# Rolling the conditional repeat passes into a nested register loop with run-time row offsets

A Trainium2 kernel in raw Bass, reviewed for correctness before it was run.

## The reference

~~~python
import numpy as np
import jax
import jax.numpy as jnp
def _softmax(x, axis=-1):
    return jax.nn.softmax(x, axis=axis)
def _gelu(x):
    return jax.nn.gelu(x, approximate=True)
def _silu(x):
    return jax.nn.silu(x)
def _sigmoid(x):
    return jax.nn.sigmoid(x)
def _layernorm(x, axis=-1, eps=1e-05):
    m = jnp.mean(x, axis=axis, keepdims=True)
    v = jnp.var(x, axis=axis, keepdims=True)
    return (x - m) / jnp.sqrt(v + eps)
def _scatter_add(tgt, idx, src, axis=0):
    return tgt.at[idx].add(src)
def _segment_sum(src, seg, n):
    return jax.ops.segment_sum(src, seg, n)
kernel_name = 'mk_prb_d1_jaxref_r8_68d156'
def setup_inputs(seed: int=0):
    np.random.seed(seed)
    _w = jnp.asarray
    def _L0_attn_setup():
        import jax, jax.numpy as jnp
        import numpy as np
        EPS = 1e-06
        def rms(z):
            return z / jnp.sqrt(jnp.mean(z * z, axis=-1, keepdims=True) + EPS)
        def polar_orthogonal(W, iters=12):
            X = W / (jnp.linalg.norm(W) + 1e-08)
            def body(X, _):
                Xn = 1.5 * X - 0.5 * (X @ X.T @ X)
                return (Xn, None)
            X, _ = jax.lax.scan(body, X, None, length=iters)
            return X
        def _reference_tuple_inner(x, Wq, Wv, Wc, identity, W_lh, W_rh):
            B, T, C = x.shape
            O_lh = polar_orthogonal(W_lh)
            O_rh = polar_orthogonal(W_rh)
            q = jnp.einsum('btc,dc->btd', x, Wq)
            v = jnp.einsum('btc,dc->btd', x, Wv)
            def step(h, q_t):
                h_new = rms(h @ O_lh.T + q_t @ O_rh.T)
                return (h_new, h_new)
            h0 = jnp.broadcast_to(identity, (B, C))
            _, qs = jax.lax.scan(step, h0, jnp.swapaxes(q, 0, 1))
            qs = jnp.swapaxes(qs, 0, 1)
            Y = jnp.einsum('btc,dc->btd', qs * v, Wc)
            return (Y, qs)
        key = jax.random.key(seed)
        ks = jax.random.split(key, 8)
        B, T, C = (4, 512, 128)
        s = 1.0 / np.sqrt(C)
        x = jax.random.normal(ks[0], (B, T, C), dtype=jnp.float32)
        Wq = jax.random.normal(ks[1], (C, C), dtype=jnp.float32) * s
        Wv = jax.random.normal(ks[2], (C, C), dtype=jnp.float32) * s
        Wc = jax.random.normal(ks[3], (C, C), dtype=jnp.float32) * s
        identity = jax.random.uniform(ks[4], (C,), dtype=jnp.float32)
        W_lh = jax.random.normal(ks[5], (C, C), dtype=jnp.float32) * s
        W_rh = jax.random.normal(ks[6], (C, C), dtype=jnp.float32) * s
        return {'x': x, 'Wq': Wq, 'Wv': Wv, 'Wc': Wc, 'identity': identity, 'W_lh': W_lh, 'W_rh': W_rh}
    _L0_attn_in = _L0_attn_setup()
    def _L0_ffn_setup():
        import jax, jax.numpy as jnp
        import numpy as np
        INPUT_SIZE = 128
        OUTPUT_SIZE = 128
        key = jax.random.key(seed)
        kx, kt, kp, ktn, kpn = jax.random.split(key, 5)
        x = jax.random.normal(kx, (8, 256, INPUT_SIZE), dtype=jnp.float32)
        theta = jax.random.normal(kt, (INPUT_SIZE, OUTPUT_SIZE), dtype=jnp.float32) * 0.02
        phi = jax.random.normal(kp, (INPUT_SIZE, OUTPUT_SIZE), dtype=jnp.float32) * 0.02
        theta_noise = jax.random.normal(ktn, (INPUT_SIZE, OUTPUT_SIZE), dtype=jnp.float32) * 0.01
        phi_noise = jax.random.normal(kpn, (INPUT_SIZE, OUTPUT_SIZE), dtype=jnp.float32) * 0.01
        return {'x': x, 'theta': theta, 'phi': phi, 'theta_noise': theta_noise, 'phi_noise': phi_noise}
    _L0_ffn_in = _L0_ffn_setup()
    _d = {'L0_attn_x': _L0_attn_in['x'], 'L0_attn_Wq': _L0_attn_in['Wq'], 'L0_attn_Wv': _L0_attn_in['Wv'], 'L0_attn_Wc': _L0_attn_in['Wc'], 'L0_attn_identity': _L0_attn_in['identity'], 'L0_attn_W_lh': _L0_attn_in['W_lh'], 'L0_attn_W_rh': _L0_attn_in['W_rh'], 'L0_ffn_theta': _L0_ffn_in['theta'], 'L0_ffn_phi': _L0_ffn_in['phi'], 'L0_ffn_theta_noise': _L0_ffn_in['theta_noise'], 'L0_ffn_phi_noise': _L0_ffn_in['phi_noise']}
    _x0 = _d['L0_attn_x']
    _d['L0_attn_x'] = jax.random.normal(jax.random.fold_in(jax.random.key(seed), 1), (8, 512, 128), dtype=_x0.dtype)
    del _x0
    return _d
def reference(L0_attn_x, L0_attn_Wq, L0_attn_Wv, L0_attn_Wc, L0_attn_identity, L0_attn_W_lh, L0_attn_W_rh, L0_ffn_theta, L0_ffn_phi, L0_ffn_theta_noise, L0_ffn_phi_noise):
    def _L0_attn_ref(x, Wq, Wv, Wc, identity, W_lh, W_rh):
        import jax, jax.numpy as jnp
        import numpy as np
        EPS = 1e-06
        def rms(z):
            return z / jnp.sqrt(jnp.mean(z * z, axis=-1, keepdims=True) + EPS)
        def polar_orthogonal(W, iters=12):
            X = W / (jnp.linalg.norm(W) + 1e-08)
            def body(X, _):
                Xn = 1.5 * X - 0.5 * (X @ X.T @ X)
                return (Xn, None)
            X, _ = jax.lax.scan(body, X, None, length=iters)
            return X
        def _reference_tuple_inner(x, Wq, Wv, Wc, identity, W_lh, W_rh):
            B, T, C = x.shape
            O_lh = polar_orthogonal(W_lh)
            O_rh = polar_orthogonal(W_rh)
            q = jnp.einsum('btc,dc->btd', x, Wq)
            v = jnp.einsum('btc,dc->btd', x, Wv)
            def step(h, q_t):
                h_new = rms(h @ O_lh.T + q_t @ O_rh.T)
                return (h_new, h_new)
            h0 = jnp.broadcast_to(identity, (B, C))
            _, qs = jax.lax.scan(step, h0, jnp.swapaxes(q, 0, 1))
            qs = jnp.swapaxes(qs, 0, 1)
            Y = jnp.einsum('btc,dc->btd', qs * v, Wc)
            return (Y, qs)
        return _reference_tuple_inner(x, Wq, Wv, Wc, identity, W_lh, W_rh)[0]
    def _L0_ffn_ref(x, theta, phi, theta_noise, phi_noise):
        import jax, jax.numpy as jnp
        import numpy as np
        INPUT_SIZE = 128
        OUTPUT_SIZE = 128
        real = jnp.einsum('bti,io->bto', x, jnp.cos(theta + theta_noise))
        imag = jnp.einsum('bti,io->bto', x, jnp.sin(phi + phi_noise))
        return jnp.sqrt(real * real + imag * imag)
    x = L0_attn_x
    xn = _layernorm(x, axis=-1)
    x = x + _L0_attn_ref(xn, L0_attn_Wq, L0_attn_Wv, L0_attn_Wc, L0_attn_identity, L0_attn_W_lh, L0_attn_W_rh) + _L0_ffn_ref(xn, L0_ffn_theta, L0_ffn_phi, L0_ffn_theta_noise, L0_ffn_phi_noise)
    return x
_drawn_inputs = setup_inputs
def setup_inputs(seed=0):
    import zlib
    import numpy as np
    out = dict(_drawn_inputs(seed))
    spreads = {}
    factors = {'L0_attn_identity': 4.661, 'L0_ffn_theta': 8.0, 'L0_ffn_theta_noise': 8.0}
    for name, (base, spread) in spreads.items():
        noise = np.random.default_rng([zlib.crc32(name.encode()), seed]).standard_normal(out[name].shape)
        drawn = base * np.exp(spread * noise) if base else spread * noise
        out[name] = jnp.asarray(drawn.astype(out[name].dtype))
    for name, factor in factors.items():
        out[name] = (out[name] * factor).astype(out[name].dtype)
    return out
~~~

## The kernel before

This version passed the check below.

Parts that the change does not touch are left out, as marked.

~~~python
from contextlib import ExitStack
import math
import concourse.bass as bass
from concourse import mybir
ALU = mybir.AluOpType
ACT = mybir.ActivationFunctionType
F32 = mybir.dt.float32
BF16 = mybir.dt.bfloat16
I32 = mybir.dt.int32
LN_EPS = 1e-5
RMS_EPS = 1e-6
NORM_EPS = 1e-8
POLAR_ITERS = 12
STEPS = 32
START = 4
TERMS = 8
DECAY = 0.72
START_WEIGHT = 0.36
TOL = 2e-5
TWO_PI_A = 6.28125
TWO_PI_B = 0.0019350051879882812
TWO_PI_C = 2.0 * math.pi - TWO_PI_A - TWO_PI_B
ROUND = 12582912.0
SIN_MAX = 3.1415925
def bass_layer(nc, x, Wq, Wv, Wc, identity, W_lh, W_rh, theta, phi, theta_noise, phi_noise, out):
    B, T, C = x.shape
    P = C
    NCHUNK = T // STEPS
    BANK = 512
    BT = BANK // P
    BATCHES = STEPS // BT
    STORES = (4, 8, 12, 16, 20, 24, 28, 30, 32)
    assert P == 128 and B * NCHUNK == P and START % 2 == 0
    E = P + 1
    PITCH = P + 2
    EPS_COL = math.sqrt(RMS_EPS * C)
    MOVES = [(j, p) for p in range(2) for j in range(0 if p else START, STEPS, 2)]
    LAST = len(MOVES)
    GUESSES = LAST - STEPS // 2
    HOPS = [j % STEPS for j in range(START - TERMS, START, 2)]
    OWN = START // 2
    ORDER = (7, 0, 1, 2, 3, 4, 5, 6)
# ... lines 43 to 48 left out
    CHECK = bounds_before(LAST)
    PAIRS = [*range(START // 2, STEPS // 2), *range(START // 2)]
    def uz(j):
        return (j // 2) * 3 + (2 if j % 2 else 0)
    def turn_of(j):
        return ORDER.index(j // BT) + 1
    PAIRS_A = {**{m: (m + 1,) for m in range(9)}, 9: (10, 11), **{m: (m + 2,) for m in range(10, 14)}}
    TILES_A = {0: 3, 2: 4, 4: 5, 6: 6, 8: 7}
    FFN_A = {7: 0, 8: 1, 11: 2, **{m: m - 11 for m in range(GUESSES, GUESSES + 13)}}
    V_A = {1: (0,), 3: (3,), 7: (7,), 13: (13, 14, 15)}
    V_B = {1: 1, 2: 2, 4: 4, 5: 5, 6: 6, 8: 8, 9: 9, 10: 10, 11: 11, 12: 12}
    V_COPIED = {1: (0,), 3: (1,), 5: (2,), 7: (3,), 9: (4,), 11: (5,), 13: (6, 7)}
    SD_AT = {0: 6, 3: 7}
    assert GUESSES == 14
    ctx = ExitStack()
    with ctx:
        def sb(name, shape, dt=F32):
            return ctx.enter_context(nc.sbuf_tensor(name, shape, dt))
        def sem(name):
            return ctx.enter_context(nc.semaphore(name))
        bank = [ctx.enter_context(nc.psum_tensor(f"bank{i}", [P, BANK], F32)) for i in range(8)]
        X = sb("X", [P, STEPS, C])
        XN = sb("XN", [P, STEPS, C])
        XF = sb("XF", [P, STEPS, C])
        OUT = sb("OUT", [P, STEPS, C])
        XNT = sb("XNT", [P, STEPS * P])
        VT = sb("VT", [P, STEPS * P])
        UZ = sb("UZ", [P, STEPS // 2 * 3, PITCH])
        W = sb("W", [P, PITCH])
        WMID = sb("WMID", [P, PITCH])
        WT = [sb(f"WT{i}", [P, P]) for i in range(2)]
        WTM = [sb(f"WTM{i}", [P, P]) for i in range(2)]
        EDGE = [sb(f"EDGE{i}", [P, B, NCHUNK]) for i in range(2)]
        HOPE = sb("HOPE", [P, B, NCHUNK])
        SUM = [sb(f"SUM{i}", [P, P]) for i in range(2)]
        DIAG = sb("DIAG", [P, P])
        SQE = sb("SQE", [P, PITCH])
        SQM = sb("SQM", [P, PITCH])
        SSE = sb("SSE", [P, 2])
        SSM = sb("SSM", [P, 1])
        RT = sb("RT", [P, STEPS])
        RINV = sb("RINV", [P, STEPS])
        EINV = sb("EINV", [P, 1])
        EINV2 = sb("EINV2", [P, 1])
        REND = sb("REND", [P, 1])
        RSTART = sb("RSTART", [P, 1])
        SHIFTED = sb("SHIFTED", [P, P])
        E0COL = sb("E0COL", [P, 1])
        PV = sb("PV", [P, 4, P])
        DIFF = sb("DIFF", [P, P])
        DIFF2 = sb("DIFF2", [P, P])
        SIZE2 = sb("SIZE2", [P, P])
        MINUS_TOL2 = sb("MINUS_TOL2", [P, 1])
        SAMES = sb("SAMES", [1, P])
        SAME = sb("SAME", [1, 1])
        FLAG = sb("FLAG", [1, 2], I32)
        STATS = sb("STATS", [P, STEPS, 6])
        MV = sb("MV", [P, STEPS, 2])
        SD = sb("SD", [P, STEPS])
        RSTD = sb("RSTD", [P, STEPS])
        WQ = sb("WQ", [P, P])
        WV = sb("WV", [P, P])
        WC = sb("WC", [P, P])
        WVT = sb("WVT", [P, P])
        WCT = sb("WCT", [P, P])
        MNT = sb("MNT", [P, 2, P])
        MNTD = sb("MNTD", [P, P])
        M = sb("M", [P, P])
        O2T = sb("O2T", [P, P])
        OL = sb("OL", [P, P])
        WP = [sb(f"WP{m}", [P, P]) for m in range(2)]
        PX = [sb(f"PX{m}", [P, P]) for m in range(2)]
        PXT = [[sb(f"PXT{m}_{par}", [P, P]) for m in range(2)] for par in range(2)]
        PP = [sb(f"PP{m}", [P, P]) for m in range(2)]
        SSW = sb("SSW", [P, 2])
        NRM = sb("NRM", [P, 2])
        NRE = sb("NRE", [P, 2])
        NRI = sb("NRI", [P, 2])
        NRH = sb("NRH", [P, 2])
        ROOT_OF_ONE = sb("ROOT_OF_ONE", [P, 2])
        H0 = sb("H0", [P, 1])
        IDENT = sb("IDENT", [P, P])
        IDENT15 = sb("IDENT15", [P, P])
        ONES = sb("ONES", [P, P])
        ONES16 = sb("ONES16", [P, P], BF16)
        EPS_LN = sb("EPS_LN", [P, 1])
        ANG = sb("ANG", [P, 2, P])
        NOISE = sb("NOISE", [P, 2, P])
        TURN = sb("TURN", [P, 2, P])
        CS = sb("CS", [P, 2 * P])
        FSQ = sb("FSQ", [P, 2, 2, 2 * P])
        FS = sb("FS", [P, 2, 2, P])
        FR = sb("FR", [P, 2, 2, P])
        x_view = x.rearrange("b (k j) c -> (b k) j c", j=STEPS)
        out_view = out.rearrange("b (k j) c -> (b k) j c", j=STEPS)
        names = """wp_loaded w_loaded h0_loaded ang_loaded ones_ready consts_ready ident_ready id15_ready
            polar_ss polar_tot polar_nrm polar_inv polar_nre polar_half wp_transposed w_transposed wt_copied
            gram_done pp_done next_done nextt_done px_copied ol_done ol_copied
            stats_done mv_done sd_done rstd_done xn_done xt_done xt_copied
            mt_done mt_copied m_done m_copied o2_done o2_copied nt_done nt_copied ntd_copied
            hop_done hop_copied rows_done uz_done uz_copied v_done v_copied
            ang_sum turn_a turn_b turn_c turn_d cs_done
            ffn_done ffn_sq ffn_sum ffn_root xf_done h0_placed edge_init eps_ready
            shift_placed e0_placed size2_done tol_ready
            pv_done y_done rinv_done out_done diff_done diff2_done same_tot same_row flag_ready stored
            redo_y redo_w redo_ss redo_r redo_t redo_wt redo_pv redo_yo redo_rinv redo_out redo_diag redo_end
            redo_h edges""".split()
        S = {n: sem(n) for n in names}
        x_loaded = [sem(f"x_loaded{b}") for b in range(BATCHES)]
        pxt_copied = [sem(f"pxt_copied{m}") for m in range(2)]
        w_ready, ss_ready, r_ready = sem("w_ready"), sem("ss_ready"), sem("r_ready")
        t_done, wt_ready = sem("t_done"), sem("wt_ready")
        y1_done, y2_done, pre_ready = sem("y1_done"), sem("y2_done"), sem("pre_ready")
        mid_ready, ssm_ready, rm_ready = sem("mid_ready"), sem("ssm_ready"), sem("rm_ready")
        tm_done, wtm_ready = sem("tm_done"), sem("wtm_ready")
        einv_ready, diag_ready = sem("einv_ready"), sem("diag_ready")
        rend_ready, shifted, start_ready = sem("rend_ready"), sem("shifted"), sem("start_ready")
        OT = PXT[POLAR_ITERS % 2]
        GRAM, NEXT, NEXTT, PRE = bank[0:2], bank[2:4], bank[4:6], bank[6:8]
        YB, PB, TB = bank[0:3]
        FB, FILL, PJ = bank[5], bank[5], bank[6:8]
        HB, XB = bank[4:6], [*bank[6:8], bank[6], *([bank[3]] * 5)]
        VB = [*([bank[4]] * 7), bank[3]]
        ROWS = TB[:, 0:P]
        TM, SHIFT_OUT = bank[3][:, 0:P], bank[5][:, P:P + 1]
        OUT_BANKS = [bank[i][:, 0:P] for i in (4, 6, 7)]
        def split(ap):
            return ap.rearrange("p (b k) -> p b k", b=B)
        def edge_new(buf):
            return buf[:, :, 1:NCHUNK]
        def edge(buf):
            return buf[:, :, :].rearrange("p b k -> p (b k)")
        def ends(ap):
            return split(ap)[:, :, 0:NCHUNK - 1]
        def tile(j):
            return slice(j * P, (j + 1) * P)
        def stationary(s):
# ... lines 186 to 190 left out
        def _(sp):
# ... lines 192 to 196 left out
                        sp.dma_start(dst[:, :], src).then_inc(S["w_loaded"], 16)
            for first, last in zip((0, *STORES), STORES):
                sp.wait_ge(S["out_done"], last)
                sp.dma_start(out_view[:, first:last, :], OUT[:, first:last, :]).then_inc(S["stored"], 16)
            sp.wait_ge(S["stored"], 16 * len(STORES))
            sp.wait_ge(S["flag_ready"], 1)
            more = sp.value_load(FLAG[0:1, 0:1], min_val=0, max_val=1)
            with sp.If(more > 0):
                sp.wait_ge(S["redo_out"], (NCHUNK - 1) * STEPS)
                sp.dma_start(out_view, OUT[:, :, :]).then_inc(S["stored"], 16)
                sp.wait_ge(S["stored"], 16 * (len(STORES) + 1))
            sp.end_ifs()
        def further_passes(eng, starts, one_step):
            eng.wait_ge(S["flag_ready"], 1)
            more = eng.value_load(FLAG[0:1, 0:1], min_val=0, max_val=1)
            with eng.If(more > 0):
                starts()
                with eng.Fori(1, NCHUNK) as p:
                    for j in range(STEPS):
                        one_step(p, j)
            eng.end_ifs()
        def redone(p, j):
            return p * STEPS + (j - STEPS)
        @block.gpsimd
        def _(pool):
            pool.memset(IDENT[:, :], 0.0).then_inc(S["ident_ready"], 1)
            pool.wait_ge(S["ident_ready"], 1)
            pool.affine_select(out=IDENT[:, :], in_=IDENT[:, :], compare_op=ALU.not_equal, fill=1.0, base=0,
                               pattern=[[-1, P]], channel_multiplier=1).then_inc(S["ident_ready"], 1)
            for src, dst in ((theta, ANG[:, 0, :]), (phi, ANG[:, 1, :]),
                             (theta_noise, NOISE[:, 0, :]), (phi_noise, NOISE[:, 1, :])):
                pool.dma_start(dst, src).then_inc(S["ang_loaded"], 16)
            pool.dma_start(H0[:, :], identity.rearrange("(c a) -> c a", a=1)).then_inc(S["h0_loaded"], 16)
            pool.wait_ge(S["ang_loaded"], 4 * 16)
            pool.tensor_tensor(ANG[:, :, :], ANG[:, :, :], NOISE[:, :, :], ALU.add).then_inc(S["ang_sum"], 1)
            pool.wait_ge(S["ang_sum"], 1)
            pool.tensor_scalar(ANG[:, 0, :], ANG[:, 0, :], math.pi / 2, None, ALU.add).then_inc(S["ang_sum"], 1)
            pool.wait_ge(S["ang_sum"], 2)
            pool.tensor_scalar(TURN[:, :, :], ANG[:, :, :], 0.5 / math.pi, ROUND, ALU.mult,
                               ALU.add).then_inc(S["turn_a"], 1)
            pool.wait_ge(S["turn_a"], 1)
            pool.tensor_scalar(TURN[:, :, :], TURN[:, :, :], ROUND, None, ALU.subtract).then_inc(S["turn_b"], 1)
            def rows_normalised(i):
                pool.wait_ge(S["rstd_done"], i + 1)
                for t in range(ORDER[i] * BT, (ORDER[i] + 1) * BT):
                    pool.tensor_scalar(XN[:, t, :], X[:, t, :], MV[:, t, 0:1], RSTD[:, t:t + 1],
                                       ALU.subtract, ALU.mult).then_inc(S["xn_done"], 1)
            def ffn_sum(f):
                pool.wait_ge(S["ffn_sq"], f + 1)
                if f >= 2:
                    pool.wait_ge(S["ffn_root"], f - 1)
                pool.tensor_tensor(FS[:, f % 2, :, :], FSQ[:, f % 2, :, 0:P], FSQ[:, f % 2, :, P:2 * P],
                                   ALU.add).then_inc(S["ffn_sum"], 1)
            def ffn_added(f):
                pool.wait_ge(S["ffn_root"], f + 1)
                pool.tensor_tensor(XF[:, 2 * f:2 * f + 2, :], X[:, 2 * f:2 * f + 2, :], FR[:, f % 2, :, :],
                                   ALU.add).then_inc(S["xf_done"], 1)
            for i in range(BATCHES):
                rows_normalised(i)
# ... lines 256 to 261 left out
            pool.tensor_tensor(SIZE2[:, :], edge(EDGE[(CHECK + 1) % 2]), edge(EDGE[(CHECK + 1) % 2]),
                               ALU.mult).then_inc(S["size2_done"], 1)
            for j in range(STEPS):
                m = GUESSES + j // 2
                pool.wait_ge(S["v_copied"], j // BT + 1)
                if j % 2:
                    pool.wait_ge(wt_ready, m + 2)
                    wt = WT[(m + 1) % 2]
                else:
                    pool.wait_ge(wtm_ready, j // 2 + 1)
                    wt = WTM[m % 2]
                if j >= 4:
                    pool.wait_ge(S["y_done"], j - 3)
                pool.tensor_tensor(PV[:, j % 4, :], VT[:, tile(j)], wt[:, :], ALU.mult).then_inc(S["pv_done"], 1)
                if j % 2 and m - 2 in FFN_A:
                    ffn_added(FFN_A[m - 2])
                if j % 2 and m in FFN_A:
                    ffn_sum(FFN_A[m])
            def again(p, j):
                pool.wait_ge(S["redo_wt"], redone(p, j) + 1)
                pool.tensor_tensor(PV[:, 0, :], VT[:, tile(j)], WT[0][:, :], ALU.mult).then_inc(S["redo_pv"], 1)
            further_passes(pool, lambda: None, again)
        @block.scalar
        def _(act):
            act.dma_start(WP[1][:, :], W_rh).then_inc(S["wp_loaded"], 16)
            act.wait_ge(S["ones_ready"], 1)
            act.activation(ROOT_OF_ONE[:, 0:1], ONES[:, 0:1], ACT.Sqrt)
            act.wait_ge(S["polar_tot"], 1)
            act.activation(NRM[:, :], PRE[0][:, 0:2], ACT.Sqrt).then_inc(S["polar_nrm"], 1)
            act.wait_ge(S["wp_transposed"], 1)
            for m in range(2):
                act.copy(PXT[0][m][:, :], PRE[1][:, m * P:(m + 1) * P]).then_inc(pxt_copied[m], 1)
            def deviations(i):
                b = ORDER[i]
# ... lines 296 to 302 left out
            for it in range(POLAR_ITERS - 1):
                if it == 0:
                    act.wait_ge(S["polar_inv"], 1)
                    for m in range(2):
                        act.wait_ge(S["next_done"], m + 1)
                        act.activation(PX[m][:, :], NEXT[m][:, 0:P], ACT.Identity,
                                       scale=NRI[:, m:m + 1]).then_inc(S["px_copied"], 1)
                    for m in range(2):
                        act.wait_ge(S["nextt_done"], m + 1)
                        act.activation(PXT[1][m][:, :], NEXTT[m][:, 0:P], ACT.Identity,
                                       scale=NRI[:, m:m + 1]).then_inc(pxt_copied[m], 1)
                else:
                    for m in range(2):
# ... lines 316 to 339 left out
            def root_of_state(s):
                act.wait_ge(ss_ready, s + 1)
                if not ends_pass(s) or s == LAST:
                    j = step_of(s)
                    act.activation(RT[:, j:j + 1], SSE[:, s % 2:s % 2 + 1], ACT.Sqrt,
                                   scale=1.0 / C).then_inc(r_ready, 1)
                    return
                e = bounds_before(s)
                act.wait_ge(einv_ready, e + 1)
                act.activation(REND[:, :], SSE[:, s % 2:s % 2 + 1], ACT.Sqrt,
                               scale=EINV2[:, 0:1]).then_inc(rend_ready, 1)
                act.wait_ge(S["e0_placed"], 1)
                act.wait_ge(shifted, e + 1)
                act.activation(RSTART[:, :], SHIFT_OUT, ACT.Identity,
                               bias=E0COL[:, 0:1]).then_inc(r_ready, 1)
            def norm_of_state(s):
                if s == 0:
                    act.wait_ge(S["rows_done"], 1)
                    act.activation(SQE[:, 0:P], ROWS, ACT.Square,
                                   accum_out=SSE[:, 0:1]).then_inc(ss_ready, 1)
                else:
                    act.wait_ge(w_ready, s)
                    act.activation(SQE[:, 0:E], W[:, 0:E], ACT.Square,
                                   accum_out=SSE[:, s % 2:s % 2 + 1]).then_inc(ss_ready, 1)
                root_of_state(s)
            def pair_copied(i):
# ... lines 366 to 370 left out
            def v_copied(b):
                act.wait_ge(S["v_done"], 2 * b + 2)
                act.copy(VT[:, b * BANK:(b + 1) * BANK], VB[b][:, :]).then_inc(S["v_copied"], 1)
            def ffn_squared(f):
                act.wait_ge(S["ffn_done"], f + 1)
# ... lines 376 to 379 left out
            def ffn_root(f):
                act.wait_ge(S["ffn_sum"], f + 1)
                if f >= 2:
                    act.wait_ge(S["xf_done"], f - 1)
                act.activation(FR[:, f % 2, :, :], FS[:, f % 2, :, :], ACT.Sqrt).then_inc(S["ffn_root"], 1)
            norm_of_state(0)
            for m in range(LAST):
# ... lines 387 to 389 left out
                else:
                    act.wait_ge(mid_ready, m + 1)
                    act.activation(SQM[:, 0:E], WMID[:, 0:E], ACT.Square, accum_out=SSM[:, 0:1]).then_inc(ssm_ready, 1)
                    act.wait_ge(ssm_ready, m + 1)
                act.activation(RT[:, j:j + 1], SSM[:, 0:1], ACT.Sqrt, scale=1.0 / C).then_inc(rm_ready, 1)
                if m - 2 in FFN_A:
                    ffn_root(FFN_A[m - 2])
                norm_of_state(m + 1)
                if m in TILES_A:
                    xt_copied(TILES_A[m])
                for i in PAIRS_A.get(m, ()):
                    pair_copied(i)
                if m in FFN_A:
                    ffn_squared(FFN_A[m])
                for b in V_COPIED.get(m, ()):
                    v_copied(b)
                if m in SD_AT:
                    deviations(SD_AT[m])
            def again(p, j):
                act.wait_ge(S["redo_w"], redone(p, j) + 1)
                act.activation(SQE[:, 0:E], W[:, 0:E], ACT.Square, accum_out=SSE[:, 0:1]).then_inc(S["redo_ss"], 1)
                act.wait_ge(S["redo_ss"], redone(p, j) + 1)
                act.activation(RT[:, j:j + 1], SSE[:, 0:1], ACT.Sqrt, scale=1.0 / C).then_inc(S["redo_r"], 1)
            further_passes(act, lambda: None, again)
        @block.vector
        def _(dve):
            dve.memset(ONES[:, :], 1.0).then_inc(S["ones_ready"], 1)
            dve.memset(ONES16[:, :], 1.0).then_inc(S["ones_ready"], 1)
            dve.memset(EPS_LN[:, :], LN_EPS).then_inc(S["consts_ready"], 1)
            dve.memset(MINUS_TOL2[:, :], -TOL * TOL).then_inc(S["tol_ready"], 1)
            for b in (YB, PB):
                dve.memset(b[:, P:E], 0.0).then_inc(S["eps_ready"], 1)
            dve.memset(UZ[:, :, P:E], EPS_COL).then_inc(S["eps_ready"], 1)
            for buf in (*EDGE, HOPE):
                dve.memset(buf[:, :, 0:1], 0.0).then_inc(S["edge_init"], 1)
            dve.wait_ge(S["ident_ready"], 2)
            dve.tensor_scalar(IDENT15[:, :], IDENT[:, :], 1.5, None, ALU.mult).then_inc(S["id15_ready"], 1)
            dve.wait_ge(S["wp_loaded"], 2 * 16)
            for m in range(2):
# ... lines 429 to 431 left out
            dve.wait_ge(S["polar_nrm"], 1)
            dve.tensor_scalar(NRE[:, :], NRM[:, :], NORM_EPS, None, ALU.add).then_inc(S["polar_nre"], 1)
            dve.wait_ge(S["polar_nre"], 1)
            dve.reciprocal(NRI[:, :], NRE[:, :]).then_inc(S["polar_inv"], 1)
            dve.wait_ge(S["polar_inv"], 1)
            dve.scalar_tensor_tensor(out=NRH[:, :], in0=NRI[:, :], scalar=-0.5, in1=NRI[:, :], op0=ALU.mult,
                                     op1=ALU.mult).then_inc(S["polar_half"], 1)
            def turns_off(n, part):
                dve.wait_ge(S["turn_b"], 1)
                if n:
                    dve.wait_ge(S["turn_c"], n)
                dve.scalar_tensor_tensor(out=ANG[:, :, :], in0=TURN[:, :, :], scalar=-part, in1=ANG[:, :, :],
                                         op0=ALU.mult, op1=ALU.add).then_inc(S["turn_c"], 1)
            def angles_clipped():
                dve.wait_ge(S["turn_c"], 3)
                dve.tensor_scalar(ANG[:, :, :], ANG[:, :, :], SIN_MAX, -SIN_MAX, ALU.min,
                                  ALU.max).then_inc(S["turn_d"], 1)
            def place_h0():
                dve.wait_ge(S["h0_loaded"], 16)
                dve.wait_ge(S["edge_init"], 3)
                for i in range(2):
                    dve.tensor_scalar(EDGE[i][:, :, 0:1], EDGE[i][:, :, 0:1], H0[:, 0:1], None,
                                      ALU.add).then_inc(S["h0_placed"], 1)
                dve.tensor_scalar(HOPE[:, :, 0:1], HOPE[:, :, 0:1], H0[:, 0:1], START_WEIGHT,
                                  ALU.add, ALU.mult).then_inc(S["h0_placed"], 1)
            def place_shift():
                dve.memset(SHIFTED[:, :], 0.0).then_inc(S["shift_placed"], 1)
                dve.wait_ge(S["shift_placed"], 1)
                dve.tensor_copy(split(SHIFTED[:, :])[:, :, 1:NCHUNK],
                                ends(IDENT[:, :])).then_inc(S["shift_placed"], 1)
            def place_e0():
                dve.tensor_reduce(E0COL[:, :], split(IDENT[:, :])[:, :, 0], mybir.AxisListType.X,
                                  ALU.add).then_inc(S["e0_placed"], 1)
            def row_stats(i, part):
                b = ORDER[i]
# ... lines 467 to 481 left out
            for it in range(POLAR_ITERS):
                for m in range(2):
# ... lines 484 to 486 left out
                    dve.scalar_tensor_tensor(out=PP[m][:, :], in0=GRAM[m][:, 0:P],
                                             scalar=-0.5 if it else NRH[:, m:m + 1],
                                             in1=IDENT15[:, :], op0=ALU.mult, op1=ALU.add).then_inc(S["pp_done"], 1)
                if it == 1:
                    row_stats(0, every)
# ... lines 492 to 551 left out
            def transposed(s):
# ... lines 553 to 557 left out
                if ends_pass(s):
                    dve.wait_ge(S["h0_placed"], 3)
                    dve.tensor_copy(edge_new(EDGE[bounds_before(s) % 2]), ends(TB[:, 0:P])).then_inc(wt_ready, 1)
                else:
                    if s >= GUESSES + 3:
                        dve.wait_ge(S["pv_done"], step_of(s) - 3)
                    dve.tensor_copy(WT[s % 2][:, :], TB[:, 0:P]).then_inc(wt_ready, 1)
            def end_prepared(s):
                j = step_of(s)
                dve.wait_ge(r_ready, s + 1)
                dve.reciprocal(EINV[:, :], RT[:, j:j + 1])
                dve.reciprocal(EINV2[:, :], SSE[:, s % 2:s % 2 + 1]).then_inc(einv_ready, 1)
                dve.wait_ge(einv_ready, bounds_before(s + 1) + 1)
                dve.tensor_scalar(DIAG[:, :], IDENT[:, :], EINV[:, 0:1], None, ALU.mult).then_inc(diag_ready, 1)
            def mid(m, j):
                dve.wait_ge(S["eps_ready"], 3)
# ... lines 574 to 576 left out
                dve.scalar_tensor_tensor(out=WMID[:, 0:E], in0=UZ[:, uz(j), 0:E], scalar=norm_of(m),
                                         in1=YB[:, 0:E], op0=ALU.mult, op1=ALU.add).then_inc(mid_ready, 1)
            def mid_norm(m):
                dve.wait_ge(mid_ready, m + 1)
# ... lines 581 to 583 left out
            def second(m, j):
                dve.wait_ge(y2_done, m + 1)
                dve.scalar_tensor_tensor(out=PB[:, 0:P], in0=UZ[:, uz(j) + 1, 0:P], scalar=norm_of(m),
                                         in1=PB[:, 0:P], op0=ALU.mult, op1=ALU.add).then_inc(pre_ready, 1)
            def end(m, j):
                dve.wait_ge(pre_ready, m + 1)
                dve.wait_ge(rm_ready, m + 1)
                dve.scalar_tensor_tensor(out=W[:, 0:E], in0=UZ[:, uz(j + 1), 0:E], scalar=RT[:, j:j + 1],
                                         in1=PB[:, 0:E], op0=ALU.mult, op1=ALU.add).then_inc(w_ready, 1)
            def mid_transposed(m, j):
                dve.wait_ge(tm_done, j // 2 + 1)
# ... lines 595 to 597 left out
            def inverses(m, j):
                dve.wait_ge(rm_ready, m + 1)
                dve.wait_ge(r_ready, m + 2)
                dve.reciprocal(RINV[:, j:j + 2], RT[:, j:j + 2]).then_inc(S["rinv_done"], 1)
            def written(j):
                dve.wait_ge(S["xf_done"], j // 2 + 1)
                dve.wait_ge(S["rinv_done"], j // 2 + 1)
                dve.wait_ge(S["y_done"], j + 1)
                dve.scalar_tensor_tensor(out=OUT[:, j, :], in0=OUT_BANKS[j % 3], scalar=RINV[:, j:j + 1],
                                         in1=XF[:, j, :], op0=ALU.mult, op1=ALU.add).then_inc(S["out_done"], 1)
            transposed(0)
            dve.wait_ge(S["uz_done"], 1)
# ... lines 610 to 621 left out
            for m in range(GUESSES, LAST):
# ... lines 623 to 631 left out
                else:
                    dve.wait_ge(t_done, LAST)
                    dve.wait_ge(S["pv_done"], STEPS - 4)
                    dve.tensor_copy(WT[LAST % 2][:, :], TB[:, 0:P]).then_inc(wt_ready, 1)
                    dve.wait_ge(S["rinv_done"], STEPS // 2 - 1)
                    dve.tensor_scalar(DIAG[:, :], IDENT[:, :], RINV[:, STEPS - 3:STEPS - 2], None,
                                      ALU.mult).then_inc(diag_ready, 1)
                inverses(m, j)
                written(j)
            written(STEPS - 1)
            dve.wait_ge(t_done, LAST + 1)
            dve.tensor_copy(edge_new(EDGE[CHECK % 2]), ends(TB[:, 0:P])).then_inc(S["edges"], 1)
            dve.wait_ge(S["edges"], 1)
            dve.tensor_tensor(DIFF[:, :], edge(EDGE[CHECK % 2]), edge(EDGE[(CHECK + 1) % 2]),
                              ALU.subtract).then_inc(S["diff_done"], 1)
            dve.wait_ge(S["diff_done"], 1)
            dve.tensor_tensor(DIFF2[:, :], DIFF[:, :], DIFF[:, :], ALU.mult).then_inc(S["diff2_done"], 1)
            dve.wait_ge(S["same_tot"], 1)
            dve.tensor_scalar(SAMES[:, :], YB[0:1, 0:P], 0.0, None, ALU.is_le, ALU.add,
                              accum_out=SAME[:, :]).then_inc(S["same_row"], 1)
            dve.wait_ge(S["same_row"], 1)
            dve.tensor_scalar(FLAG[:, 0:1], SAME[:, :], P - 0.5, None, ALU.is_lt).then_inc(S["flag_ready"], 1)
            dve.wait_ge(S["stored"], 16 * len(STORES))
            def end_normalised(n):
                j = STEPS - 1
                dve.tensor_scalar(DIAG[:, :], IDENT[:, :], RINV[:, j:j + 1], None, ALU.mult).then_inc(S["redo_diag"], 1)
                dve.wait_ge(S["redo_end"], n)
                dve.tensor_copy(edge_new(EDGE[CHECK % 2]), ends(TB[:, 0:P])).then_inc(S["edges"], 1)
            def starts():
                dve.wait_ge(S["rinv_done"], STEPS // 2)
                end_normalised(1)
            def again(p, j):
                dve.wait_ge(S["redo_y"], redone(p, j) + 1)
                dve.scalar_tensor_tensor(out=W[:, 0:E], in0=UZ[:, uz(j), 0:E],
                                         scalar=RT[:, j - 1:j] if j else ONES[:, 0:1],
                                         in1=YB[:, 0:E], op0=ALU.mult, op1=ALU.add).then_inc(S["redo_w"], 1)
                dve.wait_ge(S["redo_t"], redone(p, j) + 1)
                dve.tensor_copy(WT[0][:, :], TB[:, 0:P]).then_inc(S["redo_wt"], 1)
                dve.wait_ge(S["redo_r"], redone(p, j) + 1)
                dve.reciprocal(RINV[:, j:j + 1], RT[:, j:j + 1]).then_inc(S["redo_rinv"], 1)
                dve.wait_ge(S["redo_yo"], redone(p, j) + 1)
                dve.wait_ge(S["redo_rinv"], redone(p, j) + 1)
                dve.scalar_tensor_tensor(out=OUT[:, j, :], in0=OUT_BANKS[0], scalar=RINV[:, j:j + 1],
                                         in1=XF[:, j, :], op0=ALU.mult, op1=ALU.add).then_inc(S["redo_out"], 1)
                if j == STEPS - 1:
                    end_normalised(p + 1)
            further_passes(dve, starts, again)
        @block.tensor
        def _(pe):
            def keep_warm(n):
                for _ in range(n):
                    pe.matmul(bank[4][:, 0:P], ONES[:, :], ONES[:, :], start=True, stop=True)
            def fill(n):
                pe.wait_ge(S["ffn_sq"], STEPS // 2)
                for _ in range(n):
                    pe.matmul(FILL[:, 0:P], ONES16[:, :], ONES16[:, :], start=True, stop=True)
            pe.wait_ge(S["ones_ready"], 2)
            keep_warm(6)
            pe.wait_ge(S["wp_loaded"], 2 * 16)
# ... lines 691 to 694 left out
            pe.wait_ge(S["polar_ss"], 2)
            pe.matmul(PRE[0][:, 0:2], ONES[:, :], SSW[:, :], start=True, stop=True).then_inc(S["polar_tot"], 1)
            pe.wait_ge(S["ident_ready"], 2)
            for m in range(2):
# ... lines 699 to 746 left out
            pe.wait_ge(pxt_copied[1], POLAR_ITERS + 1)
            pe.matmul(GRAM[1][:, 0:P], OT[1][:, :], WQ[:, :], start=True, stop=True).then_inc(S["m_done"], 1)
            pe.matmul(GRAM[0][:, 0:P], WQ[:, :], OT[1][:, :], start=True, stop=True).then_inc(S["mt_done"], 1)
            pe.wait_ge(pxt_copied[0], POLAR_ITERS + 1)
            pe.wait_ge(S["m_copied"], 1)
            pe.matmul(GRAM[1][:, 0:P], M[:, :], OT[0][:, :], start=True, stop=True).then_inc(S["nt_done"], 1)
            pe.wait_ge(S["ol_copied"], 1)
            pe.matmul(NEXT[1][:, 0:P], OL[:, :], OT[0][:, :], start=True, stop=True).then_inc(S["o2_done"], 1)
            def summed(h):
                return edge(HOPE) if h == len(HOPS) - OWN else SUM[(h - 1) % 2][:, :]
# ... lines 757 to 773 left out
            def transposed(s):
                pe.wait_ge(w_ready, s)
                if ends_pass(s) and s < LAST:
                    e = bounds_before(s)
                    pe.wait_ge(diag_ready, e + 1)
                    pe.matmul(TB[:, 0:P], W[:, 0:P], DIAG[:, :], start=True, stop=True).then_inc(t_done, 1)
                    pe.wait_ge(S["shift_placed"], 2)
                    pe.wait_ge(rend_ready, e + 1)
                    pe.matmul(SHIFT_OUT, SHIFTED[:, :], REND[:, :], start=True, stop=True).then_inc(shifted, 1)
                else:
                    pe.transpose(TB[:, 0:P], W[:, 0:P], IDENT[:, :]).then_inc(t_done, 1)
            def pair(i):
                q = PAIRS[i]
# ... lines 787 to 830 left out
            for m in range(LAST):
                j = MOVES[m][0]
                pe.wait_ge(wt_ready, m + 1)
                pe.matmul(YB[:, 0:P], stationary(m), OT[0][:, :], start=True, stop=True).then_inc(y1_done, 1)
                pe.matmul(PB[:, 0:P], stationary(m), O2T[:, :], start=True, stop=True).then_inc(y2_done, 1)
                if m in TILES_A:
# ... lines 837 to 843 left out
                if m >= GUESSES:
# ... lines 845 to 850 left out
                    pe.wait_ge(mid_ready, m + 1)
                    pe.transpose(TM, WMID[:, 0:P], IDENT[:, :]).then_inc(tm_done, 1)
                    if m in FFN_A:
                        ffn(FFN_A[m])
# ... lines 855 to 863 left out
            projected(STEPS - 1)
            pe.wait_ge(wt_ready, LAST + 1)
            pe.wait_ge(diag_ready, CHECK + 1)
            pe.matmul(TB[:, 0:P], W[:, 0:P], DIAG[:, :], start=True, stop=True).then_inc(t_done, 1)
            pe.wait_ge(S["size2_done"], 1)
            pe.wait_ge(S["tol_ready"], 1)
            pe.matmul(YB[0:1, 0:P], MINUS_TOL2[:, :], SIZE2[:, :], start=True, stop=False)
            pe.wait_ge(S["diff2_done"], 1)
            pe.matmul(YB[0:1, 0:P], ONES[:, 0:1], DIFF2[:, :], start=False, stop=True).then_inc(S["same_tot"], 1)
            def end_normalised(n):
                pe.wait_ge(S["redo_diag"], n)
                pe.matmul(TB[:, 0:P], W[:, 0:P], DIAG[:, :], start=True, stop=True).then_inc(S["redo_end"], 1)
            def again(p, j):
                if j == 0:
                    pe.wait_ge(S["edges"], p + 1)
                else:
                    pe.wait_ge(S["redo_out"], redone(p, j))
                pe.matmul(YB[:, 0:P], WT[0][:, :] if j else edge(EDGE[CHECK % 2]), OT[0][:, :],
                          start=True, stop=True).then_inc(S["redo_y"], 1)
                pe.wait_ge(S["redo_w"], redone(p, j) + 1)
                pe.transpose(TB[:, 0:P], W[:, 0:P], IDENT[:, :]).then_inc(S["redo_t"], 1)
                pe.wait_ge(S["redo_pv"], redone(p, j) + 1)
                pe.matmul(OUT_BANKS[0], PV[:, 0, :], WCT[:, :], start=True, stop=True).then_inc(S["redo_yo"], 1)
                if j == STEPS - 1:
                    end_normalised(p + 1)
            further_passes(pe, lambda: end_normalised(1), again)
_INS = ['L0_attn_x', 'L0_attn_Wq', 'L0_attn_Wv', 'L0_attn_Wc', 'L0_attn_identity', 'L0_attn_W_lh', 'L0_attn_W_rh',
        'L0_ffn_theta', 'L0_ffn_phi', 'L0_ffn_theta_noise', 'L0_ffn_phi_noise']
_OUTS = [((8, 512, 128), 'float32')]
def kernel(**inputs):
    import numpy as _np
    import concourse.bacc as _bacc
    from concourse import mybir as _mybir
    from concourse.bass_utils import run_bass_kernel_spmd as _run
    nc = _bacc.Bacc("TRN2", target_bir_lowering=False, num_devices=1)
    arrays, args = {}, []
    for name in _INS:
        a = _np.ascontiguousarray(inputs[name])
        arrays[f"in_{name}_dram"] = a
        args.append(nc.dram_tensor(f"in_{name}_dram", a.shape, _mybir.dt.from_np(a.dtype), kind="ExternalInput").ap())
    for i, (shape, dtype) in enumerate(_OUTS):
        dt = _mybir.dt.from_np(_np.dtype(dtype))
        args.append(nc.dram_tensor(f"out_{i}_dram", shape, dt, kind="ExternalOutput").ap())
# ... lines 907 to 910 left out
~~~

## The change

The repeat passes, which run only when the guessed chunk starts did not settle, used to unroll all 32 steps inside the loop over passes. This version unrolls only the first pair of steps and runs the other fifteen pairs in an inner register loop, so each engine's program is much shorter. Rows of `UZ`, `VT`, `XF` and `OUT` are picked with `bass.ds` offsets. The per-step norm and its inverse move to the single columns `RTG` and `RING`, and the pass's start state is copied into `WT[0]`, so every step has the same form.

~~~diff
--- before.py
+++ after.py
@@ -87,8 +87,10 @@
         SSE = sb("SSE", [P, 2])
         SSM = sb("SSM", [P, 1])
         RT = sb("RT", [P, STEPS])
         RINV = sb("RINV", [P, STEPS])
+        RTG = sb("RTG", [P, 1])
+        RING = sb("RING", [P, 1])
         EINV = sb("EINV", [P, 1])
         EINV2 = sb("EINV2", [P, 1])
         REND = sb("REND", [P, 1])
         RSTART = sb("RSTART", [P, 1])
@@ -151,9 +153,9 @@
             ffn_done ffn_sq ffn_sum ffn_root xf_done h0_placed edge_init eps_ready
             shift_placed e0_placed size2_done tol_ready
             pv_done y_done rinv_done out_done diff_done diff2_done same_tot same_row flag_ready stored
             redo_y redo_w redo_ss redo_r redo_t redo_wt redo_pv redo_yo redo_rinv redo_out redo_diag redo_end
-            redo_h edges""".split()
+            redo_edge edges""".split()
         S = {n: sem(n) for n in names}
         x_loaded = [sem(f"x_loaded{b}") for b in range(BATCHES)]
         pxt_copied = [sem(f"pxt_copied{m}") for m in range(2)]
         w_ready, ss_ready, r_ready = sem("w_ready"), sem("ss_ready"), sem("r_ready")
@@ -205,19 +207,29 @@
                 sp.wait_ge(S["redo_out"], (NCHUNK - 1) * STEPS)
                 sp.dma_start(out_view, OUT[:, :, :]).then_inc(S["stored"], 16)
                 sp.wait_ge(S["stored"], 16 * (len(STORES) + 1))
             sp.end_ifs()
-        def further_passes(eng, starts, one_step):
+        def further_passes(eng, starts, one_step, finished):
             eng.wait_ge(S["flag_ready"], 1)
             more = eng.value_load(FLAG[0:1, 0:1], min_val=0, max_val=1)
             with eng.If(more > 0):
                 starts()
                 with eng.Fori(1, NCHUNK) as p:
-                    for j in range(STEPS):
-                        one_step(p, j)
+                    for odd in range(2):
+                        one_step(p, 0, odd)
+                    with eng.Fori(1, STEPS // 2) as q:
+                        for odd in range(2):
+                            one_step(p, q, odd)
+                    finished(p)
             eng.end_ifs()
-        def redone(p, j):
-            return p * STEPS + (j - STEPS)
+        def redone(p, q, odd):
+            return p * STEPS + q * 2 + (odd - STEPS)
+        def uz_row(q, odd):
+            return UZ[:, bass.ds(q * (uz(2) - uz(0)) + uz(odd), 1), 0:E]
+        def row(tensor, q, odd):
+            return tensor[:, bass.ds(q * 2 + odd, 1), :]
+        def one_row(ap):
+            return ap.rearrange("p (a c) -> p a c", a=1)
         @block.gpsimd
         def _(pool):
             pool.memset(IDENT[:, :], 0.0).then_inc(S["ident_ready"], 1)
             pool.wait_ge(S["ident_ready"], 1)
@@ -276,12 +288,13 @@
                 if j % 2 and m - 2 in FFN_A:
                     ffn_added(FFN_A[m - 2])
                 if j % 2 and m in FFN_A:
                     ffn_sum(FFN_A[m])
-            def again(p, j):
-                pool.wait_ge(S["redo_wt"], redone(p, j) + 1)
-                pool.tensor_tensor(PV[:, 0, :], VT[:, tile(j)], WT[0][:, :], ALU.mult).then_inc(S["redo_pv"], 1)
-            further_passes(pool, lambda: None, again)
+            def again(p, q, odd):
+                pool.wait_ge(S["redo_wt"], redone(p, q, odd) + 1)
+                pool.tensor_tensor(PV[:, 0, :], VT[:, bass.ds(q * 2 * P + odd * P, P)], WT[0][:, :],
+                                   ALU.mult).then_inc(S["redo_pv"], 1)
+            further_passes(pool, lambda: None, again, lambda p: None)
         @block.scalar
         def _(act):
             act.dma_start(WP[1][:, :], W_rh).then_inc(S["wp_loaded"], 16)
             act.wait_ge(S["ones_ready"], 1)
@@ -404,14 +417,14 @@
                 for b in V_COPIED.get(m, ()):
                     v_copied(b)
                 if m in SD_AT:
                     deviations(SD_AT[m])
-            def again(p, j):
-                act.wait_ge(S["redo_w"], redone(p, j) + 1)
+            def again(p, q, odd):
+                act.wait_ge(S["redo_w"], redone(p, q, odd) + 1)
                 act.activation(SQE[:, 0:E], W[:, 0:E], ACT.Square, accum_out=SSE[:, 0:1]).then_inc(S["redo_ss"], 1)
-                act.wait_ge(S["redo_ss"], redone(p, j) + 1)
-                act.activation(RT[:, j:j + 1], SSE[:, 0:1], ACT.Sqrt, scale=1.0 / C).then_inc(S["redo_r"], 1)
-            further_passes(act, lambda: None, again)
+                act.wait_ge(S["redo_ss"], redone(p, q, odd) + 1)
+                act.activation(RTG[:, :], SSE[:, 0:1], ACT.Sqrt, scale=1.0 / C).then_inc(S["redo_r"], 1)
+            further_passes(act, lambda: None, again, lambda p: None)
         @block.vector
         def _(dve):
             dve.memset(ONES[:, :], 1.0).then_inc(S["ones_ready"], 1)
             dve.memset(ONES16[:, :], 1.0).then_inc(S["ones_ready"], 1)
@@ -651,32 +664,32 @@
                               accum_out=SAME[:, :]).then_inc(S["same_row"], 1)
             dve.wait_ge(S["same_row"], 1)
             dve.tensor_scalar(FLAG[:, 0:1], SAME[:, :], P - 0.5, None, ALU.is_lt).then_inc(S["flag_ready"], 1)
             dve.wait_ge(S["stored"], 16 * len(STORES))
-            def end_normalised(n):
-                j = STEPS - 1
-                dve.tensor_scalar(DIAG[:, :], IDENT[:, :], RINV[:, j:j + 1], None, ALU.mult).then_inc(S["redo_diag"], 1)
+            def end_normalised(n, inverse):
+                dve.tensor_scalar(DIAG[:, :], IDENT[:, :], inverse, None, ALU.mult).then_inc(S["redo_diag"], 1)
                 dve.wait_ge(S["redo_end"], n)
-                dve.tensor_copy(edge_new(EDGE[CHECK % 2]), ends(TB[:, 0:P])).then_inc(S["edges"], 1)
+                dve.tensor_copy(edge_new(EDGE[CHECK % 2]), ends(TB[:, 0:P])).then_inc(S["redo_edge"], 1)
+                dve.wait_ge(S["redo_edge"], n)
+                dve.memset(RTG[:, :], 1.0)
+                dve.tensor_copy(WT[0][:, :], edge(EDGE[CHECK % 2])).then_inc(S["edges"], 1)
             def starts():
                 dve.wait_ge(S["rinv_done"], STEPS // 2)
-                end_normalised(1)
-            def again(p, j):
-                dve.wait_ge(S["redo_y"], redone(p, j) + 1)
-                dve.scalar_tensor_tensor(out=W[:, 0:E], in0=UZ[:, uz(j), 0:E],
-                                         scalar=RT[:, j - 1:j] if j else ONES[:, 0:1],
-                                         in1=YB[:, 0:E], op0=ALU.mult, op1=ALU.add).then_inc(S["redo_w"], 1)
-                dve.wait_ge(S["redo_t"], redone(p, j) + 1)
+                end_normalised(1, RINV[:, STEPS - 1:STEPS])
+                dve.wait_ge(S["edges"], 2)
+            def again(p, q, odd):
+                dve.wait_ge(S["redo_y"], redone(p, q, odd) + 1)
+                dve.scalar_tensor_tensor(out=one_row(W[:, 0:E]), in0=uz_row(q, odd), scalar=RTG[:, 0:1],
+                                         in1=one_row(YB[:, 0:E]), op0=ALU.mult, op1=ALU.add).then_inc(S["redo_w"], 1)
+                dve.wait_ge(S["redo_t"], redone(p, q, odd) + 1)
                 dve.tensor_copy(WT[0][:, :], TB[:, 0:P]).then_inc(S["redo_wt"], 1)
-                dve.wait_ge(S["redo_r"], redone(p, j) + 1)
-                dve.reciprocal(RINV[:, j:j + 1], RT[:, j:j + 1]).then_inc(S["redo_rinv"], 1)
-                dve.wait_ge(S["redo_yo"], redone(p, j) + 1)
-                dve.wait_ge(S["redo_rinv"], redone(p, j) + 1)
-                dve.scalar_tensor_tensor(out=OUT[:, j, :], in0=OUT_BANKS[0], scalar=RINV[:, j:j + 1],
-                                         in1=XF[:, j, :], op0=ALU.mult, op1=ALU.add).then_inc(S["redo_out"], 1)
-                if j == STEPS - 1:
-                    end_normalised(p + 1)
-            further_passes(dve, starts, again)
+                dve.wait_ge(S["redo_r"], redone(p, q, odd) + 1)
+                dve.reciprocal(RING[:, :], RTG[:, :]).then_inc(S["redo_rinv"], 1)
+                dve.wait_ge(S["redo_yo"], redone(p, q, odd) + 1)
+                dve.wait_ge(S["redo_rinv"], redone(p, q, odd) + 1)
+                dve.scalar_tensor_tensor(out=row(OUT, q, odd), in0=one_row(OUT_BANKS[0]), scalar=RING[:, 0:1],
+                                         in1=row(XF, q, odd), op0=ALU.mult, op1=ALU.add).then_inc(S["redo_out"], 1)
+            further_passes(dve, starts, again, lambda p: end_normalised(p + 1, RING[:, 0:1]))
         @block.tensor
         def _(pe):
             def keep_warm(n):
                 for _ in range(n):
@@ -872,22 +885,19 @@
             pe.matmul(YB[0:1, 0:P], ONES[:, 0:1], DIFF2[:, :], start=False, stop=True).then_inc(S["same_tot"], 1)
             def end_normalised(n):
                 pe.wait_ge(S["redo_diag"], n)
                 pe.matmul(TB[:, 0:P], W[:, 0:P], DIAG[:, :], start=True, stop=True).then_inc(S["redo_end"], 1)
-            def again(p, j):
-                if j == 0:
+            def again(p, q, odd):
+                if isinstance(q, int) and q == 0 and odd == 0:
                     pe.wait_ge(S["edges"], p + 1)
                 else:
-                    pe.wait_ge(S["redo_out"], redone(p, j))
-                pe.matmul(YB[:, 0:P], WT[0][:, :] if j else edge(EDGE[CHECK % 2]), OT[0][:, :],
-                          start=True, stop=True).then_inc(S["redo_y"], 1)
-                pe.wait_ge(S["redo_w"], redone(p, j) + 1)
+                    pe.wait_ge(S["redo_out"], redone(p, q, odd))
+                pe.matmul(YB[:, 0:P], WT[0][:, :], OT[0][:, :], start=True, stop=True).then_inc(S["redo_y"], 1)
+                pe.wait_ge(S["redo_w"], redone(p, q, odd) + 1)
                 pe.transpose(TB[:, 0:P], W[:, 0:P], IDENT[:, :]).then_inc(S["redo_t"], 1)
-                pe.wait_ge(S["redo_pv"], redone(p, j) + 1)
+                pe.wait_ge(S["redo_pv"], redone(p, q, odd) + 1)
                 pe.matmul(OUT_BANKS[0], PV[:, 0, :], WCT[:, :], start=True, stop=True).then_inc(S["redo_yo"], 1)
-                if j == STEPS - 1:
-                    end_normalised(p + 1)
-            further_passes(pe, lambda: end_normalised(1), again)
+            further_passes(pe, lambda: end_normalised(1), again, lambda p: end_normalised(p + 1))
 _INS = ['L0_attn_x', 'L0_attn_Wq', 'L0_attn_Wv', 'L0_attn_Wc', 'L0_attn_identity', 'L0_attn_W_lh', 'L0_attn_W_rh',
         'L0_ffn_theta', 'L0_ffn_phi', 'L0_ffn_theta_noise', 'L0_ffn_phi_noise']
 _OUTS = [((8, 512, 128), 'float32')]
 def kernel(**inputs):
~~~

## The check

The check is the build for the chip, then a run in the instruction-level simulator with its race detector on. The run must end, and the outputs must be finite and agree with the reference within bounds. The ways it can end:

A. it passes
B. a data race: two accesses to the same memory (SBUF, PSUM or DRAM) that nothing orders, a PSUM bank conflict among them
C. a semaphore race: a wait that different increments can meet, or an increment or clear that is not ordered with a wait and can change what the wait sees
D. deadlock or hang: instructions wait on each other for ever, whether the build finds the cycle, the simulator stops, or the run times out
E. NaN or inf turns up in an output or on the way
F. wrong values: finite, but they differ from the reference by more than the check allows
G. a read of memory that was never written or still holds another tile's data, or an access out of bounds
H. the build refuses the kernel: no space, an operand or instruction that the hardware rules do not allow, or a check of the builder such as low-precision accumulation
I. the chip stops the program with an error

## The review, before the run

The edit is confined to code under `If(more > 0)`. The build must accept it in every case. The simulator executes it only if `FLAG` is 1, so both paths are considered.

**Indices.** `uz(j)` is `(j // 2) * 3`, plus 2 when j is odd. `uz_row` gives `q*3 + uz(odd)`, at most 15·3+2 = 47 of 48 rows. `row` gives at most 15·2+1 = 31 of 32. The `VT` slice starts at most at 15·256+128 = 3968 and ends at 4096, the tensor's width. The outer loop already treats its end as exclusive: the SP waits for `(NCHUNK - 1) * STEPS` = 480. So q runs 1 to 15, with pair 0 peeled.

**Shapes.** `one_row` makes `W` and `YB` `[P,1,129]` to match `UZ[:, ds, 0:E]`. `OUT_BANKS[0]` becomes `[P,1,128]` to match `XF` and `OUT`. Each vector instruction has one PSUM input, within the limit on the Trainium skill's PSUM page.

**Counts.** `redone(p,q,odd)` is 32p+2q+odd−32, so it is 0 at the first step and 479 at the last. Each `redo_*` step semaphore gets one increment per step and is waited at `redone+1`. PE waits for `redo_out` at `redone`, the number of steps already finished.

`edges` gets one increment from the check and one from `starts`, so p=1 waits for 2. Each `finished(p)` adds one, so p=2 waits for 3. `redo_diag`, `redo_end` and `redo_edge` reach 1 in `starts` and p+1 after pass p, which matches `n`. The wait chain PE → DVE → ACT/Pool → DVE → PE has no cycle, and each of these semaphores has one incrementing engine.

**RTG, the place with most new sharing.**
- DVE sets it to 1.0 before a pass, which replaces the old `ONES` scalar at j=0.
- ACT overwrites it at step j only after `redo_w`, so DVE's scalar read at j is finished. The reciprocal of step j−1 finished earlier, behind its own `redo_rinv` wait.
- DVE's next read follows its `redo_r` wait.
- The memset carries no increment, but the next `tensor_copy` on DVE increments `edges`. PE waits on that before `redo_y`, and DVE reads `RTG` only after `redo_y`. The passing version used the same pattern for `EINV` behind `einv_ready`.

The Trainium skill's VectorE page warns that a `[P,1]` scalar read by the next op without a semaphore is stale. Here a semaphore chain stands between.

**RING.** It is read after the `redo_rinv` wait. The next write needs a later `redo_y`, which follows `redo_out`, or `redo_diag` at a pass end. `finished` on DVE runs after step 31, so it holds step 31's inverse.

**WT[0], now written at pass starts too.** The last main-pass Pool reader is j=31 (m=29, so `WT[30 % 2]`). `written(31)` waits for `y_done` 32, which follows that product. Inside the passes, `redo_yo` implies Pool has read it, and `redo_y` implies PE has.

**EDGE.** The copy into `WT[0]` waits for `redo_edge`. Column 0 keeps h0. The next overwrite comes a whole pass later, behind `edges` and `redo_y`.

**W, TB, DIAG, PV and the output bank.** PE's `end_normalised` waits for `redo_diag`, after DVE's `TB` copy. DVE's `redo_end` wait covers the reuse of `DIAG`. `PV[:, 0, :]` and bank 4 are released through `redo_yo` and `redo_out`. PE and DVE do not meet in a bank. `OUT` is rewritten only after `stored` reaches 144.

**Space and names.** Two `[P,1]` tensors are added to well under 200 KiB per partition. `redo_edge` replaces `redo_h`, so the semaphore count is unchanged. `RTG` and `RING` are written before any read.

**Numerics.** The arithmetic is the same per step, and the epsilon column of `YB` is untouched.

**Least trusted:** the builder's handling of run-time offsets, especially the last `scalar_tensor_tensor`, where `OUT` and `XF` both carry a register offset, and the Pool product with a register-held `VT` start. The nested `Fori` inside `If` and the waits on two registers are also new here. No rule shown forbids any of these, and the pointer scalars are kept static.

Chances: A 82%, B 3%, C 1%, D 3%, E 1%, F 2%, G 1%, H 6%, I 1%.

Forecast: A

## The result

The version passed the check. It also gave the right result on a Trainium2 chip.

## Why

The version built, ended in the simulator with no fault reported, agreed with the reference, and also gave the right result on the chip. The new loops sit under `If(more > 0)`, and no run shown says which way `FLAG` came out. The passes show that the builder accepts the nested `Fori` and the `bass.ds` offsets. That the repeat passes are correct when entered rests on the reading below.

**The start of a pass.** DVE writes `WT[0]` from `EDGE` and increments `edges` on that copy. PE takes it through `pe.wait_ge(S["edges"], p + 1)`. The check gives 1 and `starts()` gives 2, which is the wait for p = 1; each `finished(p)` adds one more.
- The `EDGE` copy now increments `redo_edge` instead. Had it kept incrementing `edges` beside the new copy, `starts()` would raise it from 1 to 3. PE's wait for 2 could then pass before `WT[0]` was filled (not run).
- The first pair is peeled, so q is the Python integer 0 there, and `isinstance(q, int) and q == 0 and odd == 0` selects the right wait. Inside the inner loop q is a loop value and the test fails, as it should. With an inner loop from 0 and no peeled pair, no step would wait for `edges` (not run).

**`RTG`.** One column now carries the norm from step to step.
- At a pass start, `dve.memset(RTG[:, :], 1.0)` stands before the copy that increments `edges`. PE's wait on `edges`, then `redo_y`, brings the order back to DVE before the scalar read.
- ACT writes `RTG` only after its wait for `redo_w`, which DVE raises on the instruction that reads the old value.
- ACT's next write also needs a later `redo_w`. By then DVE has passed its `redo_rinv` wait, so the reciprocal of the earlier step is finished.
- With the memset after the `edges` increment, no semaphore would cover it before the scalar read (not run).

**`RING`.** DVE waits for `redo_rinv` before it uses the inverse for `OUT`. `finished(p)` runs after step 31 and still finds that step's inverse there. The next write comes only in the next pass.

**Counts.** `redone` is 32(p−1) + 2q + odd, so it runs from 0 to 479 over 15 passes. The SP's wait for `redo_out` at `(NCHUNK - 1) * STEPS` = 480 therefore matches. `n` is 1 in `starts()` and p+1 after pass p, equal to the counts of `redo_diag`, `redo_end` and `redo_edge`.

**Offsets.** The largest `UZ` row is 15·3 + 2 = 47 of 48. The largest `OUT` and `XF` row is 31 of 32. The last `VT` slice ends at 4096, the tensor's width. The stride `uz(2) - uz(0)` is 3 because each pair holds three rows; a stride of 2 would read wrong rows while staying in bounds (not run).

The evidence does not settle whether any of these steps ran, in the simulator or on the chip.

## On a chip

The Trainium skill's VectorE page reports stale `[P,1]` scalar reads on silicon when no semaphore stands between two consecutive VectorE instructions, so the order of `RTG` and `RING` matters on a chip; in the code both have a semaphore chain, which for the `RTG` memset hangs on the increment of the copy after it. The chip run gave the right result, but nothing shown says that it entered the repeat passes, so their behaviour there stays open.

## The review in hindsight

The forecast was right. The step most worth copying was the trace of `RTG`, though the result may not have tested it. The review saw that "The memset carries no increment" and followed the order through `edges`, PE and `redo_y` instead of stopping at the missing increment. The counts were closed with numbers: 0 to 479 for the steps, and 2 then 3 for `edges`.

It named the builder's handling of run-time offsets as least trusted, in the last `scalar_tensor_tensor` and in the Pool product, and gave a refusal by the build the largest share after a pass, 6%. The build accepted them.

It noted that the branch executes only if `FLAG` is 1. It did not add that a pass could then come about without testing the new loops, which limits what the result confirms.

## What to carry to other kernels

When an unrolled loop becomes a register loop, check that every Python-time choice on the index is still made where it matters, and peel the trips that differ. When per-step columns become one shared column, name for each write the semaphore that shows the last reader is finished. Recount a semaphore whenever an increment moves to a different instruction. For code under a run-time condition, find out whether the run entered it before taking a pass as proof of that code.
